# A change to a kernel

A Trainium2 kernel in Tile for eight cores. Each change is traced through the code before it is run; then its result is given, and at the end why.

## The inputs

From the reference program:

~~~python
kernel_name = 'mk_adaln_ffn_d1_seqx_r4_637a3e'
_drawn_inputs = setup_float32
def setup_float32(seed: int=0):
    np.random.seed(seed)
    _w = jnp.asarray
    def _rec_inputs():
        import jax
        import jax.numpy as jnp
        _rk = jax.random.key(0)
        x = -0.000125 + 0.9999 * jax.random.normal(jax.random.fold_in(_rk, 1), (32, 64, 256), jnp.float32)
        _lenS = 64 - jax.random.randint(jax.random.fold_in(_rk, 7), (32,), 0, max(1, 64 // 4) + 1, jnp.int32)
        _lenS2 = 64 - jax.random.randint(jax.random.fold_in(_rk, 8), (32,), 0, max(1, 64 // 4) + 1, jnp.int32)
        cond_1024 = jax.random.uniform(jax.random.fold_in(_rk, 11), (32, 256), jnp.float32, 0.0, 0.999927)
        return (x, cond_1024)
    x, cond_1024 = _rec_inputs()
    def _L0_cond_setup():
        import jax, jax.numpy as jnp
        import numpy as np
        DT = 0.001
        key = jax.random.key(0)
        k1, k2 = jax.random.split(key)
        inputs = jax.random.normal(k1, (16, 512, 256), dtype=jnp.float32)
        initial_state = jax.random.uniform(k2, (16, 256), dtype=jnp.float32)
        return {'inputs': inputs, 'initial_state': initial_state}
    _L0_cond_all = _L0_cond_setup()
    _L0_cond_in = {k: v for k, v in _L0_cond_all.items() if k in ()}
    del _L0_cond_all
    def _L0_ffn_setup():
        import jax, jax.numpy as jnp
        import numpy as np
        HID, FFN, E, K = (256, 1024, 8, 2)
        CAP_FACTOR = 1.25
        key = jax.random.key(0)
        k1, k2, k3, k4 = jax.random.split(key, 4)
        B, T = (4, 512)
        x = jax.random.normal(k1, (B, T, HID), dtype=jnp.float32)
        router_w = jax.random.normal(k2, (E, HID), dtype=jnp.float32) * 0.02
        w1 = jax.random.normal(k3, (E, HID, FFN), dtype=jnp.float32) * 0.02
        w2 = jax.random.normal(k4, (E, FFN, HID), dtype=jnp.float32) * 0.02
        return {'x': x, 'router_w': router_w, 'w1': w1, 'w2': w2}
    _L0_ffn_all = _L0_ffn_setup()
    _L0_ffn_in = {k: v for k, v in _L0_ffn_all.items() if k in ('router_w', 'w1', 'w2')}
    del _L0_ffn_all
    return {'x': x, 'cond_1024': cond_1024, 'L0_ffn_router_w': _L0_ffn_in['router_w'], 'L0_ffn_w1': _L0_ffn_in['w1'], 'L0_ffn_w2': _L0_ffn_in['w2']}
def setup_float32(seed=0):
    import zlib
    import numpy as np
    out = dict(_drawn_inputs(seed))
    spreads = {}
    factors = {}
    for name, (base, spread) in spreads.items():
        noise = np.random.default_rng([zlib.crc32(name.encode()), seed]).standard_normal(out[name].shape)
        drawn = base * np.exp(spread * noise) if base else spread * noise
        out[name] = jnp.asarray(drawn.astype(out[name].dtype))
    for name, factor in factors.items():
        out[name] = (out[name] * factor).astype(out[name].dtype)
    return out
def setup_inputs():
    return {k: jnp.asarray(v).astype(jnp.bfloat16) for k, v in setup_float32(0).items()}
~~~

## The kernel

This version passes the check below.

~~~python
import numpy as np
import ml_dtypes
import concourse.bass as bass
from concourse import mybir
from concourse.kernels.custom_comms import mesh
BF = mybir.dt.bfloat16
F32 = mybir.dt.float32
I32 = mybir.dt.int32
I8 = mybir.dt.int8
U32 = mybir.dt.uint32
ALU = mybir.AluOpType
ACT = mybir.ActivationFunctionType
AX = mybir.AxisListType
R = 8
J = 16
H = 256
F = 1024
CAP = 640
BIG = 2.0**100
EARLY = 64
OFF = 256
FIX = float(2**24)
RATE = float(np.float32(0.001)) * FIX
G = [list(range(R))]
def input_shard_spec():
    eight = ("core_a", "core_b", "hbm")
    return {
        "x": (eight, None, None),
        "cond_1024": (eight, None),
        "L0_ffn_w1": (eight, None, None),
        "L0_ffn_w2": (eight, None, None),
    }
def _bf(a):
    return np.ascontiguousarray(a.astype(ml_dtypes.bfloat16))
def _tables():
    p = np.arange(128)
    ident = np.eye(128)
    upper = p[:, None] <= p[None, :]
    iota_e = np.tile(np.arange(8), (128, 2))
    iota_j = np.tile(np.arange(1, J + 1) - OFF, (128, 8))
    mine = p[:, None] // J == np.arange(8)[None, :]
    before = p[None, :8] < p[:, None] // J
    token = np.stack([p + 1, p + 129], 1)
    tokens = np.tile(np.arange(1, 257), (128, 1))
    return _bf(np.concatenate([upper - OFF * ident, upper, iota_e, iota_j, mine, before, token, tokens], 1))
def kernel(tc, ins, outs):
    nc = tc.nc
    x, cond, rw = ins["x"], ins["cond_1024"], ins["L0_ffn_router_w"]
    w1, w2 = ins["L0_ffn_w1"], ins["L0_ffn_w2"]
    out = outs[0]
    ov = out.rearrange("(s g b) t h -> (b t) s g h", s=R, g=2)
    V, A, P, T, S = nc.vector, nc.scalar, nc.gpsimd, nc.tensor, nc.sync
    tables = _tables()
    t1 = nc.inline_tensor(tables, name="t1")
    with tc.sbuf_pool(name="sb", bufs=1) as sb, tc.psum_pool(name="ps", bufs=8) as ps:
        def bank(shape, dtype, name):
            return ps.tile(shape, dtype, name=name, tag="bank")
        xs = sb.tile([128, 2, H], BF, name="xs")
        c1 = sb.tile([128, tables.shape[1]], BF, name="c1")
        one = sb.tile([128, 128], BF, name="one")
        cr = sb.tile([128, H], BF, name="cr")
        w1s = sb.tile([128, 2, F], BF, name="w1s")
        w2s = sb.tile([128, 8, H], BF, name="w2s")
        cd = sb.tile([128, H], BF, name="cd")
        tri = sb.tile([128, 65], BF, name="tri")
        ind = sb.tile([128, 2, 65], BF, name="ind")
        ident = [sb.tile([128, 128], BF, name=f"ident{i}") for i in range(2)]
        rwt = [sb.tile([128, 2, 10], BF, name=f"rwt{i}") for i in range(2)]
        void = sb.tile([128, 10], BF, name="eight")
        toks = sb.tile([128, 9], F32, name="toks")
        A.preload_act_table(ACT.Gelu)
        V.memset(cr[:], 0.0)
        V.memset(one[:], 1.0)
        S.dma_start(out=xs[:], in_=x.rearrange("(g b) t h -> (b t) g h", b=2))
        A.dma_start(out=cd[:], in_=cond[:, :].unsqueeze(0).to_broadcast([32, 4, H]))
        S.dma_start(out=cr[0:R], in_=rw[:, :])
        A.dma_start(out=c1[:], in_=t1[:])
        third = ((0, 3), (3, 6), (6, 8))
        for a, b in third:
            S.dma_start(out=w1s[:, :, a * 128 : b * 128], in_=w1[0, :, a * 128 : b * 128].rearrange("(k p) f -> p k f", p=128))
        for a, b in third:
            S.dma_start(out=w2s[:, a:b], in_=w2[0, a * 128 : b * 128].rearrange("(k p) h -> p k h", p=128))
        V.memset(tri[:], 1.0)
        V.memset(toks[:], 0.0)
        V.memset(ind[:], 1000.0)
        for i in range(2):
            V.memset(ident[i][:], 1.0 - 2 * i)
            V.memset(rwt[i][:], (2 * i - 1) * BIG)
        V.memset(void[:, 0:8], 0.0)
        V.memset(void[:, 8:10], BIG / 256)
        def select(t, pattern, base, mult, op):
            P.affine_select(t, t, pattern, op, 0.0, base=base, channel_multiplier=mult)
        half = [slice(b * 64, b * 64 + 64) for b in range(2)]
        for b in range(2):
            select(tri[half[b]], [[1, 65]], -1, -1, ALU.is_ge)
        for b in range(2):
            select(ind[half[b]], [[-2, 2], [0, 65]], -b, 1, ALU.is_equal)
        for i in range(2):
            select(ident[i][:], [[-1, 128]], 0, 1, ALU.is_equal)
        upoff, upper = (c1[:, i * 128 : (i + 1) * 128] for i in range(2))
        ones = one[:]
        iota_e = c1[:, 256:272].rearrange("p (k e) -> p k e", k=2)
        iota_j = c1[:, 272:400].rearrange("p (e j) -> p e j", e=8)
        mine = c1[:, 400:408]
        before = c1[:, 408:416]
        token = c1[:, 416:418]
        tokens = c1[:, 418:674]
        xall = [sb.tile([128, R, H], BF, name=f"xall{g}") for g in range(2)]
        cntr = sb.tile([128, R, 2], BF, name="cntr")
        tokr = sb.tile([128, R, 9], F32, name="tokr")
        info = sb.tile([128, 3], BF, name="info")
        xr = [sb.tile([128, R, J], BF, name=f"xr{k}") for k in range(2)]
        sall = sb.tile([128, R, 256], BF, name="sall")
        pieces = ((0, 1), (1, 1), (2, 1), (3, 2), (5, 2), (7, 1))
        yall = [sb.tile([128, n, H], BF, name=f"yall{s}") for s, n in pieces]
        ysrc = [yall[i][:, s, :] for i, (s0, n) in enumerate(pieces) for s in range(n)]
        o = sb.tile([128, R, 2, H], BF, name="o")
        def expert(xr, early, gates):
            ht = sb.tile([128, 8, 128], BF, name="ht")
            groups = ((0, 2), (2, 2), (4, 2), (6, 1), (7, 1))
            h1 = [bank([128, fs, 128], F32, "h1") for f0, fs in groups]
            def up(i, k):
                f0, fs = groups[i]
                for f in range(fs):
                    fo = (f0 + f) * 128
                    T.matmul(h1[i][:, f, :], lhsT=w1s[:, k, fo : fo + 128], rhs=xr[k][:], start=k == 0 and f == 0, stop=k == 1 and f == fs - 1)
            for i, (f0, fs) in enumerate(groups):
                up(i, 0)
                up(i, 1)
                A.activation(ht[:, f0 : f0 + fs, :], h1[i][:], ACT.Gelu, scale=1000.0)
            early()
            gs = gates()
            ysend = sb.tile([128, H], BF, name="ysend")
            cut = (0, 96, H)
            y = [bank([128, cut[c + 1] - cut[c]], F32, "y") for c in range(2)]
            for f in range(8):
                for c in (1, 0):
                    T.matmul(y[c][:], lhsT=ht[:, f, :], rhs=w2s[:, f, cut[c] : cut[c + 1]], start=f == 0, stop=f == 7)
            A.mul(ysend[:, 0 : cut[1]], y[0][:], gs)
            V.tensor_tensor(out=ysend[:, cut[1] : H], in0=y[1][:], in1=gs.to_broadcast([128, H - cut[1]]), op=ALU.mult)
            return ysend
        def dispatch(stok, d):
            xsend = [sb.tile([128, 8, J], BF, name=f"xsend{k}") for k in range(2)]
            xt = [[bank([128, 4, J], F32, "xt") for h in range(2)] for k in range(2)]
            for g in (1, 0):
                for k in range(2):
                    for h in range(2):
                        T.matmul(xt[k][h][:], lhsT=stok[:, g, k * 128 : (k + 1) * 128], rhs=d[:, g, h * 4 : h * 4 + 4].rearrange("p e j -> p (e j)"), start=g == 1, stop=g == 0)
            for k in range(2):
                A.copy(xsend[k][:, 0:4], xt[k][0][:])
                V.tensor_copy(xsend[k][:, 4:8], xt[k][1][:])
            return xsend
        with tc.manual_schedule(engines={mybir.EngineType.PE, mybir.EngineType.DVE, mybir.EngineType.Activation}):
            with tc.collective(
                replica_groups=G, shared_outs=[xall[0][:], xall[1][:], cntr[:], tokr[:], info[:], xr[0][:], xr[1][:], *(y[:] for y in yall)], sems=3 + len(pieces)
            ) as cc:
                junk = bank([128, 128], F32, "junk")
                def warm(n):
                    for _ in range(n):
                        T.matmul(junk[:], lhsT=one[:], rhs=one[:], start=True, stop=True)
                lg = [bank([128, 10], F32, f"lg{g}") for g in range(2)]
                warm(18)
                for g in range(2):
                    T.matmul(lg[g][:], lhsT=one[:], rhs=void[:], start=True, stop=False)
                rx = sb.tile([128, 2, H], BF, name="rx")
                for g in range(2):
                    V.tensor_scalar(out=rx[:, g], in0=xs[:, g], scalar1=0.0, scalar2=None, op0=ALU.max)
                cum = [[bank([128, 2, 65], F32, f"cum{g}{b}") for b in range(2)] for g in range(2)]
                for g in range(2):
                    for k in range(2):
                        for b in range(2):
                            T.matmul(cum[g][b][:, k], lhsT=rx[half[b], g, k * 128 : (k + 1) * 128], rhs=tri[half[b]], start=k == 0, stop=False)
                for chunks in (((0, 0), (1, 1)), ((1, 0), (0, 1))):
                    for k in range(2):
                        for g, b in chunks:
                            T.matmul(cum[g][b][:, k], lhsT=cd[half[b], k * 128 : (k + 1) * 128], rhs=ind[half[b], g], start=False, stop=k == 1)
                warm(0)
                crt = bank([128, 2, R], F32, "crt")
                for k in range(2):
                    T.matmul(crt[:, k, :], lhsT=cr[:, k * 128 : (k + 1) * 128], rhs=ident[0][:, 0:R], start=True, stop=True)
                warm(5)
                st = sb.tile([128, 2, 128], BF, name="st")
                fl = sb.tile([128, 2, 2, 65], BF, name="fl")
                c24 = [sb.tile([128, 2, 2, 65], I32, name=f"c24_{g}") for g in range(2)]
                top = [c[:].bitcast(I8).rearrange("p b k (t q) -> p b k t q", q=4)[:, :, :, :, 3] for c in c24]
                for b in range(2):
                    V.tensor_scalar(out=c24[0][:, b], in0=cum[0][b][:], scalar1=RATE, scalar2=None, op0=ALU.mult)
                for b in (1, 0):
                    A.mul(c24[1][:, b], cum[1][b][:], RATE)
                for i in range(2):
                    A.mul(rwt[i][:, :, 0:8], crt[:], 1.0 - 2 * i)
                P.tensor_copy(fl[:, 1], top[1][:, 1])
                A.copy(fl[:, 0], top[1][:, 0])
                for b in range(2):
                    V.tensor_tensor(out=st[:, :, half[b]], in0=top[0][:, b, :, 1:65], in1=top[0][:, b, :, 0:64], op=ALU.subtract)
                cc.remote_dma_broadcast_einops(xall[0][0:EARLY], xs[0:EARLY, 0, :], remote_sem=cc.sems[2], repeat="R p c -> S p R c")
                stok = sb.tile([128, 2, H], BF, name="stok")
                stp = [bank([128, 2, 128], BF if g == 0 else F32, f"stp{g}") for g in range(2)]
                for i in range(2):
                    for k in range(2):
                        T.matmul(lg[1][half[1]], lhsT=fl[:, 1, k, 1 - i : 65 - i], rhs=rwt[i][:, k], start=False, stop=i == k == 1)
                for k in range(2):
                    T.matmul(lg[0][half[0]], lhsT=st[:, k, half[0]], rhs=rwt[0][:, k], start=False, stop=k == 1)
                for i in range(2):
                    for k in range(2):
                        T.matmul(lg[1][half[0]], lhsT=fl[:, 0, k, 1 - i : 65 - i], rhs=rwt[i][:, k], start=False, stop=i == k == 1)
                for k in range(2):
                    T.matmul(lg[0][half[1]], lhsT=st[:, k, half[1]], rhs=rwt[0][:, k], start=False, stop=k == 1)
                for k in range(2):
                    for i in range(2):
                        for b in (1, 0):
                            T.matmul(stp[1][half[b], k], lhsT=fl[:, b, k, 1 - i : 65 - i], rhs=ident[i][:], start=i == 0, stop=i == 1)
                for k in range(2):
                    T.transpose(stp[0][:, k, :], st[:, k, :], ident[0][:])
                warm(2)
                mx = sb.tile([128, 2, 8], F32, name="mx")
                mi = sb.tile([128, 2, 8], U32, name="mi")
                oh = [sb.tile([128, 16], BF, name=f"oh{g}") for g in range(2)]
                oha = [sb.tile([128, 16], BF, name=f"oha{g}") for g in range(2)]
                dm = sb.tile([128, 2, 1], F32, name="dm")
                th = sb.tile([128, 2, 1], F32, name="th")
                gate = sb.tile([128, 2, 2], F32, name="gate")
                og = sb.tile([128, 2, 16], BF, name="og")
                def onehot(out, index):
                    V.tensor_tensor(out=out[:].rearrange("p (k e) -> p k e", k=2), in0=iota_e, in1=index.unsqueeze(2).to_broadcast([128, 2, 8]), op=ALU.is_equal)
                for g in (1, 0):
                    V.max(mx[:, g, :], lg[g][:])
                for g in (1, 0):
                    V.max_index(mi[:, g, :], mx[:, g, :], lg[g][:])
                for g in (1, 0):
                    onehot(oha[g], mi[:, g, 0:2])
                P.tensor_tensor(out=dm[:], in0=mx[:, :, 0:1], in1=mx[:, :, 1:2], op=ALU.subtract)
                for g in (1, 0):
                    A.copy(stok[:, g], stp[g][:].rearrange("p k h -> p (k h)"))
                A.activation(th[:], dm[:], ACT.Tanh, scale=500.0)
                pos = [bank([128, 8], F32, f"pos{g}") for g in range(2)]
                d = sb.tile([128, 2, 8, J], BF, name="d")
                for g in (1, 0):
                    todo = [(ones, 1, k) for k in range(2) if g == 0] + [(upoff, g, k) for k in range(2)]
                    for i, (m, gg, k) in enumerate(todo):
                        T.matmul(pos[g][:], lhsT=m, rhs=oha[gg][:, k * 8 : k * 8 + 8], start=i == 0, stop=i == len(todo) - 1)
                warm(4)
                for g in (1, 0):
                    V.tensor_tensor(out=d[:, g], in0=iota_j, in1=pos[g][:].unsqueeze(2).to_broadcast([128, 8, J]), op=ALU.is_equal)
                ml = sb.tile([128, 2, 2], U32, name="ml")
                V.tensor_scalar(out=ml[:], in0=mi[:, :, 0:2], scalar1=7, scalar2=None, op0=ALU.bitwise_and)
                for g in range(2):
                    onehot(oh[g], ml[:, g])
                P.tensor_scalar(out=gate[:, :, 0:1], in0=th[:], scalar1=0.5, scalar2=0.5, op0=ALU.mult, op1=ALU.add)
                P.tensor_scalar(out=gate[:, :, 1:2], in0=th[:], scalar1=-0.5, scalar2=0.5, op0=ALU.mult, op1=ALU.add)
                for g in range(2):
                    P.tensor_tensor(
                        out=og[:, g].rearrange("p (k e) -> p k e", k=2), in0=oh[g][:].rearrange("p (k e) -> p k e", k=2), in1=gate[:, g].unsqueeze(2).to_broadcast([128, 2, 8]), op=ALU.mult
                    )
                xsend = dispatch(stok, d)
                for k in range(2):
                    cc.remote_dma_broadcast_einops(xr[k][:], xsend[k][:], remote_sem=cc.sems[(0, 8)[k]], rearrange="R p S j -> S p R j")
                ti = bank([128, 1], F32, "ti")
                for g in range(2):
                    T.matmul(ti[:], lhsT=d[:, g].rearrange("p e j -> p (e j)"), rhs=token[:, g : g + 1], start=g == 0, stop=g == 1)
                pp = bank([128, 2, 16], F32, "pp")
                T.matmul(pp[:, 0, :], lhsT=upper, rhs=oh[0][:], start=True, stop=True)
                T.matmul(pp[:, 1, :], lhsT=ones, rhs=oh[0][:], start=True, stop=False)
                T.matmul(pp[:, 1, :], lhsT=upper, rhs=oh[1][:], start=False, stop=True)
                cnt = bank([128, 24], F32, "cnt")
                for g in range(2):
                    T.matmul(cnt[:, 0:16], lhsT=ones, rhs=oh[g][:], start=g == 0, stop=g == 1)
                for i in range(4):
                    T.matmul(cnt[0:1, 16:24], lhsT=ones[:, 0:1], rhs=oha[i // 2][:, i % 2 * 8 : i % 2 * 8 + 8], start=i == 0, stop=i == 3)
                A.copy(toks[:, 0:1], ti[:])
                cnts = sb.tile([128, 16], BF, name="cnts")
                V.tensor_copy(cnts[:].rearrange("p (e k) -> p e k", k=2), cnt[:, 0:16].rearrange("p (k e) -> p e k", k=2))
                V.tensor_scalar(out=toks[0:1, 1:9], in0=cnt[0:1, 16:24], scalar1=float(J), scalar2=None, op0=ALU.is_gt)
                cc.remote_dma_broadcast_einops(cntr[:], cnts[:].rearrange("p (e k) -> p e k", k=2), remote_sem=cc.sems[1], rearrange="R p S k -> S p R k")
                cc.remote_dma_broadcast_einops(tokr[:], toks[:], remote_sem=cc.sems[1], repeat="R p c -> S p R c")
                pk = sb.tile([128, 2, 16], BF, name="pk")
                for g in range(2):
                    V.tensor_tensor(out=pk[:, g], in0=pp[:, g], in1=oh[g][:], op=ALU.mult)
                warm(8)
                inf = bank([128, 3, 8], F32, "inf")
                parts = [[og[:, g, k * 8 : k * 8 + 8] for g in range(2) for k in range(2)]] + [[pk[:, g, k * 8 : k * 8 + 8] for g in range(2)] for k in range(2)]
                for c, part in enumerate(parts):
                    for i, p in enumerate(part):
                        T.matmul(inf[:, c, :], lhsT=d[:, i * 2 // len(part)].rearrange("p e j -> p (e j)"), rhs=p, start=i == 0, stop=i == len(part) - 1)
                infm = sb.tile([128, 3, 8], F32, name="infm")
                V.tensor_tensor(out=infm[:], in0=inf[:], in1=mine.unsqueeze(1).to_broadcast([128, 3, 8]), op=ALU.mult)
                infs = sb.tile([128, 3, 1], BF, name="infs")
                with nc.allow_low_precision("one of the eight terms is not zero"):
                    V.reduce_sum(out=infs[:], in_=infm[:], axis=AX.X)
                cc.remote_dma_broadcast_einops(xall[0][EARLY:128], xs[EARLY:128, 0, :], remote_sem=cc.sems[2], repeat="R p c -> S p R c")
                cc.remote_dma_broadcast_einops(info[:], infs[:].rearrange("p c o -> p (c o)"), remote_sem=cc.sems[2], rearrange="R (S j) c -> S (R j) c", sizes={"j": J})
                cc.remote_dma_broadcast_einops(xall[1][:], xs[:, 1, :], remote_sem=cc.sems[3], repeat="R p c -> S p R c")
                for k in range(2):
                    cc.wait_inc(cc.sems[(0, 8)[k]], 16, acquire=[xr[k][:]])
                cc.wait_inc(cc.sems[1], 32, acquire=[cntr[:], tokr[:]])
                cc.wait_inc(cc.sems[2], 48, acquire=[info[:], xall[0][:]])
                rem = sb.tile([128, 2], F32, name="rem")
                def scatter(r):
                    V.tensor_scalar(out=sall[:, r], in0=tokens, scalar1=tokr[:, r, 0:1], scalar2=None, op0=ALU.is_equal)
                def room():
                    offr = sb.tile([128, 2, R], F32, name="offr")
                    off = sb.tile([128, 2, 1], F32, name="off")
                    V.tensor_tensor(out=offr[:], in0=cntr[:].rearrange("p r k -> p k r"), in1=before.unsqueeze(1).to_broadcast([128, 2, R]), op=ALU.mult)
                    V.reduce_sum(out=off[:], in_=offr[:], axis=AX.X)
                    V.tensor_scalar(out=rem[:], in0=off[:].rearrange("p k o -> p (k o)"), scalar1=-1.0, scalar2=float(CAP), op0=ALU.mult, op1=ALU.add)
                    V.tensor_scalar(out=rem[:], in0=rem[:], scalar1=0.0, scalar2=None, op0=ALU.max)
                    scatter(0)
                def gates():
                    fit = sb.tile([128, 2], F32, name="fit")
                    V.tensor_tensor(out=fit[:], in0=info[:, 1:3], in1=rem[:], op=ALU.is_le)
                    gs = sb.tile([128, 1], F32, name="gs")
                    V.scalar_tensor_tensor(out=gs[:], in0=fit[:, 0:1], scalar=fit[:, 1:2], in1=info[:, 0:1], op0=ALU.mult, op1=ALU.mult)
                    scatter(1)
                    return gs[:]
                flag = sb.tile([1, 1], I32, name="flag")
                ysend = expert(xr, room, gates)
                for r in range(2, R):
                    scatter(r)
                for i, (s0, n) in enumerate(pieces):
                    cc.remote_dma_broadcast_einops(
                        yall[i][:], ysend[s0 * J : (s0 + n) * J, :], remote_sem=cc.sems[min(3 + i, 7)], repeat="R (s j) h -> S (R j) s h", sizes={"j": J}
                    )
                cc.wait_inc(cc.sems[3], 32, acquire=[yall[0][:], xall[1][:]])
                for i in (1, 2, 3):
                    cc.wait_inc(cc.sems[3 + i], 16, acquire=[yall[i][:]])
                cc.wait_inc(cc.sems[7], 32, acquire=[yall[4][:], yall[5][:]])
            po = [[bank([128, n, H], F32, "po") for g in range(2)] for s0, n in pieces]
            def residual(i):
                s0, n = pieces[i]
                T.matmul(po[i][0][:], lhsT=ident[0][:], rhs=xall[0][:, s0 : s0 + n], start=True, stop=False)
            for i in range(4):
                residual(i)
            for i, (s0, n) in enumerate(pieces):
                for g in (1, 0):
                    for s in range(s0, s0 + n):
                        T.matmul(po[i][g][:, s - s0], lhsT=sall[:, s, g * 128 : (g + 1) * 128], rhs=ysrc[s], start=g == 1, stop=g == 1 or s == s0 + n - 1)
                if i in (3, 4):
                    residual(i + 1)
                V.tensor_tensor(out=o[:, s0 : s0 + n, 1], in0=po[i][1][:], in1=xall[1][:, s0 : s0 + n], op=ALU.add)
                if i == 4:
                    with nc.allow_low_precision("a sum of up to 64 ones, in an integer"):
                        V.reduce_sum(out=flag[:], in_=tokr[0:1, :, 1:9], axis=AX.XY)
                A.copy(o[:, s0 : s0 + n, 0], po[i][0][:])
                S.dma_start(out=ov[:, s0 : s0 + n], in_=o[:, s0 : s0 + n])
            full = nc.values_load(flag[0:1, 0:1], min_val=0, max_val=64)
        with tc.If(full > 0):
            stall = sb.tile([128, R, 2, 2, 128], BF, name="stall")
            stmine = sb.tile([128, 2, 2, 128], BF, name="stmine")
            V.tensor_copy(stmine[:, 0], st[:])
            for b in range(2):
                V.tensor_tensor(out=stmine[:, 1, :, half[b]], in0=fl[:, b, :, 1:65], in1=fl[:, b, :, 0:64], op=ALU.subtract)
            mesh.tile_mesh_allgather_device(
                tc,
                stall[:].rearrange("p r g k t -> p r (g k t)"),
                stmine[:].rearrange("p g k t -> p (g k t)"),
                "R p f -> S p R f",
                replica_groups=G,
            )
            facts = sb.tile([128, 8, 2, 3], BF, name="facts")
            for g in range(2):
                V.tensor_tensor(out=facts[:, :, g, 0], in0=og[:, g, 0:8], in1=og[:, g, 8:16], op=ALU.add)
                for k in range(2):
                    V.tensor_copy(facts[:, :, g, 1 + k], pk[:, g, k * 8 : k * 8 + 8])
            factr = sb.tile([128, R, 2, 3], BF, name="factr")
            mesh.tile_mesh_alltoall_device(
                tc, factr[:].rearrange("p r g c -> p r (g c)"), facts[:].rearrange("p e g c -> p e (g c)"), replica_groups=G
            )
            run = sb.tile([128, R, 2], F32, name="run")
            V.memset(run[:, 0], float(CAP))
            for r in range(1, R):
                V.tensor_tensor(out=run[:, r], in0=run[:, r - 1], in1=cntr[:, r - 1], op=ALU.subtract)
            V.tensor_scalar(out=run[:], in0=run[:], scalar1=0.0, scalar2=None, op0=ALU.max)
            ga = sb.tile([128, R, 2], F32, name="ga")
            ok = sb.tile([128, R, 2, 2], F32, name="ok")
            V.tensor_tensor(out=ok[:], in0=factr[:, :, :, 1:3], in1=run[:].unsqueeze(2).to_broadcast([128, R, 2, 2]), op=ALU.is_le)
            V.tensor_tensor(out=ga[:], in0=ok[:, :, :, 0], in1=ok[:, :, :, 1], op=ALU.mult)
            V.tensor_tensor(out=ga[:], in0=ga[:], in1=factr[:, :, :, 0], op=ALU.mult)
            part = sb.tile([128, R, 2, H], BF, name="part")
            with tc.For_i(0, R, 2) as r0:
                hq = sb.tile([128, 8, 2, 2, 128], BF, name="hq")
                for f in range(8):
                    hp = bank([128, 2, 2, 128], F32, "hp")
                    for k in range(2):
                        T.matmul(hp[:], lhsT=w1s[:, k, f * 128 : f * 128 + 128], rhs=stall[:, bass.ds(r0, 2), :, k], start=k == 0, stop=k == 1)
                    A.activation(hq[:, f], hp[:], ACT.Gelu, scale=1000.0)
                for r in range(2):
                    for g in range(2):
                        yp = bank([128, H], F32, "yp")
                        for f in range(8):
                            T.matmul(yp[:], lhsT=hq[:, f, r, g], rhs=w2s[:, f], start=f == 0, stop=f == 7)
                        V.tensor_tensor(
                            out=part[:, bass.ds(r0 + r, 1), g], in0=yp[:].unsqueeze(1), in1=ga[:, bass.ds(r0 + r, 1), g : g + 1].to_broadcast([128, 1, H]), op=ALU.mult
                        )
            parts = sb.tile([128, R, 2, H], BF, name="parts")
            mesh.tile_mesh_alltoall_device(
                tc, parts[:].rearrange("p r g h -> p r (g h)"), part[:].rearrange("p r g h -> p r (g h)"), replica_groups=G
            )
            total = sb.tile([128, 2, H], F32, name="total")
            V.reduce_sum(out=total[:], in_=parts[:].rearrange("p r g h -> p g h r"), axis=AX.X)
            osend = sb.tile([128, 2, H], BF, name="osend")
            V.tensor_tensor(out=osend[:], in0=total[:], in1=xs[:], op=ALU.add)
            oall = sb.tile([128, R, 2, H], BF, name="oall")
            mesh.tile_mesh_allgather_device(
                tc, oall[:].rearrange("p r g h -> p r (g h)"), osend[:].rearrange("p g h -> p (g h)"), "R p f -> S p R f", replica_groups=G
            )
            S.dma_start(out=ov, in_=oall[:])
~~~

## The check

Each version is built for the chip and then run in the instruction-level simulator with its race detector on. The run must end, and the outputs must be finite and agree with the reference within bounds. A version can fail by a data race, a semaphore race, a deadlock, NaN or inf, wrong values, a read of memory that it has not written, or a refusal by the build. The simulator fills memory that was never written with NaN and refuses most reads of bytes that still belong to an earlier tile. Tile gives a tile its slot at its first write; tiles of one tag take their slots in the order in which the code first writes them, while other ready work may be reordered; a deadlock over slots is found when the kernel is built.

## Change 1, to the kernel above

~~~diff
--- before.py
+++ after.py
@@ -142,10 +142,10 @@
         def dispatch(stok, d):
             xsend = [sb.tile([128, 8, J], BF, name=f"xsend{k}") for k in range(2)]
             xt = [[bank([128, 4, J], F32, "xt") for h in range(2)] for k in range(2)]
-            for g in (1, 0):
+            for g in range(2):
                 for k in range(2):
                     for h in range(2):
-                        T.matmul(xt[k][h][:], lhsT=stok[:, g, k * 128 : (k + 1) * 128], rhs=d[:, g, h * 4 : h * 4 + 4].rearrange("p e j -> p (e j)"), start=g == 1, stop=g == 0)
+                        T.matmul(xt[k][h][:], lhsT=stok[:, g, k * 128 : (k + 1) * 128], rhs=d[:, g, h * 4 : h * 4 + 4].rearrange("p e j -> p (e j)"), start=g == 0, stop=g == 1)
             for k in range(2):
                 A.copy(xsend[k][:, 0:4], xt[k][0][:])
                 V.tensor_copy(xsend[k][:, 4:8], xt[k][1][:])
@@ -170,7 +170,7 @@
                     for k in range(2):
                         for b in range(2):
                             T.matmul(cum[g][b][:, k], lhsT=rx[half[b], g, k * 128 : (k + 1) * 128], rhs=tri[half[b]], start=k == 0, stop=False)
-                for chunks in (((0, 0), (1, 1)), ((1, 0), (0, 1))):
+                for chunks in (((0, 0), (0, 1)), ((1, 0), (1, 1))):
                     for k in range(2):
                         for g, b in chunks:
                             T.matmul(cum[g][b][:, k], lhsT=cd[half[b], k * 128 : (k + 1) * 128], rhs=ind[half[b], g], start=False, stop=k == 1)
@@ -183,36 +183,32 @@
                 fl = sb.tile([128, 2, 2, 65], BF, name="fl")
                 c24 = [sb.tile([128, 2, 2, 65], I32, name=f"c24_{g}") for g in range(2)]
                 top = [c[:].bitcast(I8).rearrange("p b k (t q) -> p b k t q", q=4)[:, :, :, :, 3] for c in c24]
-                for b in range(2):
-                    V.tensor_scalar(out=c24[0][:, b], in0=cum[0][b][:], scalar1=RATE, scalar2=None, op0=ALU.mult)
-                for b in (1, 0):
-                    A.mul(c24[1][:, b], cum[1][b][:], RATE)
-                for i in range(2):
-                    A.mul(rwt[i][:, :, 0:8], crt[:], 1.0 - 2 * i)
+                V.tensor_scalar(out=c24[0][:, 0], in0=cum[0][0][:], scalar1=RATE, scalar2=None, op0=ALU.mult)
+                for g, b in ((0, 1), (1, 1), (1, 0)):
+                    A.mul(c24[g][:, b], cum[g][b][:], RATE)
+                A.copy(rwt[0][:, :, 0:8], crt[:])
                 P.tensor_copy(fl[:, 1], top[1][:, 1])
                 A.copy(fl[:, 0], top[1][:, 0])
                 for b in range(2):
                     V.tensor_tensor(out=st[:, :, half[b]], in0=top[0][:, b, :, 1:65], in1=top[0][:, b, :, 0:64], op=ALU.subtract)
+                V.tensor_scalar(out=rwt[1][:, :, 0:8], in0=crt[:], scalar1=-1.0, scalar2=None, op0=ALU.mult)
                 cc.remote_dma_broadcast_einops(xall[0][0:EARLY], xs[0:EARLY, 0, :], remote_sem=cc.sems[2], repeat="R p c -> S p R c")
                 stok = sb.tile([128, 2, H], BF, name="stok")
                 stp = [bank([128, 2, 128], BF if g == 0 else F32, f"stp{g}") for g in range(2)]
+                for b in range(2):
+                    for k in range(2):
+                        T.matmul(lg[0][half[b]], lhsT=st[:, k, half[b]], rhs=rwt[0][:, k], start=False, stop=k == 1)
                 for i in range(2):
                     for k in range(2):
-                        T.matmul(lg[1][half[1]], lhsT=fl[:, 1, k, 1 - i : 65 - i], rhs=rwt[i][:, k], start=False, stop=i == k == 1)
-                for k in range(2):
-                    T.matmul(lg[0][half[0]], lhsT=st[:, k, half[0]], rhs=rwt[0][:, k], start=False, stop=k == 1)
-                for i in range(2):
-                    for k in range(2):
-                        T.matmul(lg[1][half[0]], lhsT=fl[:, 0, k, 1 - i : 65 - i], rhs=rwt[i][:, k], start=False, stop=i == k == 1)
-                for k in range(2):
-                    T.matmul(lg[0][half[1]], lhsT=st[:, k, half[1]], rhs=rwt[0][:, k], start=False, stop=k == 1)
-                for k in range(2):
+                        for b in (1, 0):
+                            T.matmul(lg[1][half[b]], lhsT=fl[:, b, k, 1 - i : 65 - i], rhs=rwt[i][:, k], start=False, stop=i == k == 1)
+                for k in range(2):
+                    T.transpose(stp[0][:, k, :], st[:, k, :], ident[0][:])
+                def floors(k):
                     for i in range(2):
                         for b in (1, 0):
                             T.matmul(stp[1][half[b], k], lhsT=fl[:, b, k, 1 - i : 65 - i], rhs=ident[i][:], start=i == 0, stop=i == 1)
-                for k in range(2):
-                    T.transpose(stp[0][:, k, :], st[:, k, :], ident[0][:])
-                warm(2)
+                floors(0)
                 mx = sb.tile([128, 2, 8], F32, name="mx")
                 mi = sb.tile([128, 2, 8], U32, name="mi")
                 oh = [sb.tile([128, 16], BF, name=f"oh{g}") for g in range(2)]
@@ -223,24 +219,27 @@
                 og = sb.tile([128, 2, 16], BF, name="og")
                 def onehot(out, index):
                     V.tensor_tensor(out=out[:].rearrange("p (k e) -> p k e", k=2), in0=iota_e, in1=index.unsqueeze(2).to_broadcast([128, 2, 8]), op=ALU.is_equal)
-                for g in (1, 0):
-                    V.max(mx[:, g, :], lg[g][:])
-                for g in (1, 0):
-                    V.max_index(mi[:, g, :], mx[:, g, :], lg[g][:])
-                for g in (1, 0):
-                    onehot(oha[g], mi[:, g, 0:2])
+                V.max(mx[:, 0, :], lg[0][:])
+                V.max_index(mi[:, 0, :], mx[:, 0, :], lg[0][:])
+                V.max(mx[:, 1, :], lg[1][:])
+                onehot(oha[0], mi[:, 0, 0:2])
+                V.max_index(mi[:, 1, :], mx[:, 1, :], lg[1][:])
+                onehot(oha[1], mi[:, 1, 0:2])
                 P.tensor_tensor(out=dm[:], in0=mx[:, :, 0:1], in1=mx[:, :, 1:2], op=ALU.subtract)
-                for g in (1, 0):
+                for g in range(2):
                     A.copy(stok[:, g], stp[g][:].rearrange("p k h -> p (k h)"))
                 A.activation(th[:], dm[:], ACT.Tanh, scale=500.0)
                 pos = [bank([128, 8], F32, f"pos{g}") for g in range(2)]
                 d = sb.tile([128, 2, 8, J], BF, name="d")
-                for g in (1, 0):
-                    todo = [(ones, 1, k) for k in range(2) if g == 0] + [(upoff, g, k) for k in range(2)]
-                    for i, (m, gg, k) in enumerate(todo):
-                        T.matmul(pos[g][:], lhsT=m, rhs=oha[gg][:, k * 8 : k * 8 + 8], start=i == 0, stop=i == len(todo) - 1)
+                for k in range(2):
+                    T.matmul(pos[0][:], lhsT=upoff, rhs=oha[0][:, k * 8 : k * 8 + 8], start=k == 0, stop=k == 1)
+                for k in range(2):
+                    T.matmul(pos[1][:], lhsT=ones, rhs=oha[0][:, k * 8 : k * 8 + 8], start=k == 0, stop=False)
+                floors(1)
+                for k in range(2):
+                    T.matmul(pos[1][:], lhsT=upoff, rhs=oha[1][:, k * 8 : k * 8 + 8], start=False, stop=k == 1)
                 warm(4)
-                for g in (1, 0):
+                for g in range(2):
                     V.tensor_tensor(out=d[:, g], in0=iota_j, in1=pos[g][:].unsqueeze(2).to_broadcast([128, 8, J]), op=ALU.is_equal)
                 ml = sb.tile([128, 2, 2], U32, name="ml")
                 V.tensor_scalar(out=ml[:], in0=mi[:, :, 0:2], scalar1=7, scalar2=None, op0=ALU.bitwise_and)
~~~

### Trace

1. The diff, hunk by hunk.
 - `dispatch`: the `xt` accumulation runs g=0 then g=1, with `start` and `stop` swapped. It touches the four `xt` banks.
 - `chunks`: the order of the `cd` matmuls into the four `cum` banks changes.
 - c24/rwt: `c24[0][:, 1]` moves from Vector to Scalar, `rwt[0]` becomes a Scalar copy, and `rwt[1]` moves to Vector after `st`. Both rwt writers read bank `crt`.
 - lg/stp: `lg[0]` now precedes `lg[1]`, the transposes into `stp[0]` come before `stp[1]`, `stp[1]` is split into `floors(0)` and `floors(1)`, and `warm(2)` goes.
 - max/pos: the Vector order is g=0 first, the `stok` copies are g=0 first, and `pos[1]` now carries the `ones` term over group 0. `floors(1)` sits inside the `pos[1]` group, and `d` is written g=0 first.

2. `xt`. For xt[0][0] the two writes are g=0 (`start=g == 0`) and g=1 (`stop=g == 1`). The sweep is g outermost, then k, then h, so every bank gets its start before its accumulation, and each `xt[k][h]` has its own bank. The first reads of `stok[:, 0]` and `d[:, 0]` follow their writers in program order. Closed.

3. `cum`. Does a start clear a neighbour's partial sum? For cum[0][0] the rx matmul at k=0 has `start=True`, clearing the bank's bits and filling columns [0, 0:65]. The k=1 matmul has start False and lands on clear bits in columns [1, 0:65], so it overwrites. The `cd` matmuls then add with `start=False`. The new chunks visit (0,0),(0,1) for k=0,1 and then (1,0),(1,1). Each of the four pairs still gets k=0 and k=1 once, with stop at k=1.
 Row tiles: b=0 uses rows 0-63 and b=1 rows 64-127. The Trainium skill's PSUM page warns that different row tiles must not write one bank at the same time. Bank cum[g][b] only ever receives row tile b, in both the rx and the cd loops, so neighbouring matmuls on different row tiles hit different banks. That closes it.

4. c24. Vector writes `c24[0][:, 0]` from cum[0][0]. Scalar writes `A.mul(c24[g][:, b], cum[g][b][:], RATE)` for (0,1), (1,1), (1,0). The union is all four halves. Readers: `st[:, :, half[0]]` needs the Vector half, and `st[:, :, half[1]]` needs the Scalar half through the bitcast view `top[0]`. Is the cross-engine read ordered? Tile tracks dependencies by tile access, and `top` is a view of the same tile, so a semaphore goes from Scalar to Vector.
 Value: 2^24 times cum/1000, where cum is about 1000·cond plus a relu sum of tens, so the integer is a little above 2^24 at most and its top byte is 0 or 1. The scaling expression and output dtype are unchanged, and both engines compute in fp32. Any conversion difference is about one unit of 2^24 and matters only within that distance of an integer. Closed, with a very small residue.

5. rwt. `A.copy(rwt[0][:, :, 0:8], crt[:])` equals a multiply by 1.0. Vector's `scalar1=-1.0` equals the old `1.0 - 2 * 1`. Columns 8:10 still hold -BIG and +BIG from the memset. Both engines read bank `crt`: could they collide? The PSUM page says two engines on one bank and quadrant raise a collision, reads against reads included. Tile's bank-level tracking serializes any same-bank pair of two engines within a tensor, so Vector's read waits for Scalar's. A PSUM source with a bf16 SBUF destination is legal for both.

6. lg. Each `lg[g]` opens with the `void` matmul, `start=True`, over 128 partitions. The later writes are `start=False` on `half[b]`, 64 partitions being two whole quadrants, with bits set by the first. lg[0]: b=0 k=0,1, then b=1 k=0,1. lg[1]: i=0 k=0 b=1,0, and so on up to i=1 k=1, stop. That gives four adds per half as before, using `fl` shifted 1 then 0 against +rw and -rw. All contractions are 128 rows, so no row-tile clash arises. Complete before `V.max` by data dependency.

7. stp. In `floors(0)`: i=0 b=1 start, b=0 start, i=1 b=1, b=0. The start for b=0 clears quadrants 0-1 only, leaving b=1's bits in quadrants 2-3. `floors(1)` starts again and clears the bits of the whole bank in those quadrants. Are the k=0 columns lost? Only bits are cleared, not data, and k=0 is already finished. No other matmul writes stp[1] between. `stp[0]` is written only by transposes, which overwrite, and each 128-column row has even length and an aligned start. Scalar copies `stp[1]` only after `floors(1)`, which is traced earlier than the copy? In the text, the `A.copy(stok[:, g], ...)` lines come BEFORE the `floors(1)` call.

8. Consequence of that order. Trace order is: `floors(0)`, the Vector block, then `for g in range(2): A.copy(stok[:, g], stp[g][:]...)`, then `pos`, and only then `floors(1)`. Tile derives dependencies from access history as instructions are traced. The Scalar copy of `stp[1][:]`, [128, 2, 128], therefore depends on `floors(0)` alone. It reads `stp[1][:, 1, :]`, 128 fp32 columns that nobody has written under that tile.
 `floors(1)` then becomes a write after that read and waits for the copy, so no reordering rescues it: Tensor and Scalar are in `manual_schedule`, and the write is ordered behind the read as WAR. Is there another writer of k=1 before? `stp[1]` appears as an output only inside `floors`. The slot is a former bank, such as a `cum` bank, which held [128, 2, 65] fp32, so columns 128-255 of the new tile were at most partly written, and by an earlier tile.

9. What the copy meets. The simulator refuses a read of bytes that still belong to an earlier tile and holds NaN in bytes never written. Columns 128-129 of the slot hold the old tile's data if it was a `cum` bank, and 130-255 were never written. The read is illegal before any value propagates. If it were let through, `stok[:, 1, 128:256]` would carry NaN into `xt[1]`. The read of unwritten bytes comes first.

10. Remaining places. `pos[0]` = upoff over oha[0]. `pos[1]` = ones over oha[0], two matmuls, start at k=0, then upoff over oha[1], stop at k=1. Slots are thus numbered g=0 first. Consumers (`ti`, `inf`, `xt`) all use `d`, so the renumbering is consistent, and the count test against J is order-free. `floors(1)` inside the group is in another bank. Closed.
 Bank slots: junk, lg×2, cum×4 and crt make 8. stp0, stp1, pos0 and pos1 take four of the five released by the c24 and rwt reads, and the later `xt` wait only on earlier-traced readers. No slot cycle.
 Vector order: each `max` precedes its `max_index`, and each `max_index` its `onehot`. Closed. The lost `warm(2)` wrote only `junk`, which nobody reads.

11. Forecast. The reorderings of `cum`, `lg`, `pos` and `xt` hold, as do the moved engines. The split of `stp[1]` does not: `A.copy(stok[:, 1], ...)` is traced before `floors(1)` fills columns k=1, and this is certain on every schedule. The first failure should be the refused read of unwritten or earlier-tile PSUM bytes; NaN is the second possibility.

Verdict before the run: it reads memory that it has not written, or goes out of bounds (chance of passing: 4 in 100).

### Result

The version read memory that it had not written, or went out of bounds.

~~~text
concourse.bass_interp.WorkerFailure: Worker process crashed during simulation: 2 (exit code 1), 4 (exit code 1), 6 (exit code 1), 7 (exit code 1), 8 (exit code 1)
Worker 2 raised RuntimeError: Attempt to read data for psum tensor stp1_234 (id: 10) accessed memory that's potentially conflicting with
- cum00_189 (line 57, id: 4)
(The other workers' errors are in this exception's `raised`, and on stderr.)
~~~

## Trying a fix

Step 8 found it. The message shows worker 2's read of `stp1_234` (id 10) meeting bytes of `cum00_189` (id 4): the `stok[:, 1]` copy precedes `floors(1)`. The repair must copy after it; moving only that copy keeps the split.

~~~diff
--- before.py
+++ after.py
@@ -227,6 +227,5 @@
                 onehot(oha[1], mi[:, 1, 0:2])
                 P.tensor_tensor(out=dm[:], in0=mx[:, :, 0:1], in1=mx[:, :, 1:2], op=ALU.subtract)
-                for g in range(2):
-                    A.copy(stok[:, g], stp[g][:].rearrange("p k h -> p (k h)"))
+                A.copy(stok[:, 0], stp[0][:].rearrange("p k h -> p (k h)"))
                 A.activation(th[:], dm[:], ACT.Tanh, scale=500.0)
                 pos = [bank([128, 8], F32, f"pos{g}") for g in range(2)]
@@ -237,4 +236,5 @@
                     T.matmul(pos[1][:], lhsT=ones, rhs=oha[0][:, k * 8 : k * 8 + 8], start=k == 0, stop=False)
                 floors(1)
+                A.copy(stok[:, 1], stp[1][:].rearrange("p k h -> p (k h)"))
                 for k in range(2):
                     T.matmul(pos[1][:], lhsT=upoff, rhs=oha[1][:, k * 8 : k * 8 + 8], start=False, stop=k == 1)
~~~

Both column blocks of `stp[1]` are now written before Scalar reads them, and `dispatch` still follows that copy. `stp[1]` holds its bank slightly longer, but `pos` and `xt` can take banks released by earlier readers, so no slot cycle appears. The `Tanh` activation now precedes the copy and needs only `dm`. The remaining risk is a fault in the moved `c24` conversion or the new group order that the refused read hid; it looks small. Chance of passing: 90 in 100.

The patched version passed the check.

The pass confirms that reading `stp[1]` after `floors(1)` cures the fault in the simulator; the patched version was not run on a chip. Scalar's copy into `stok[:, 1]` now waits for `floors(1)`, which is the order that was missing, and comes after the `Tanh`. Calling `floors(1)` before the copy loop would also serve, but would take it out of the `pos[1]` group.

## Why change 1 failed

The deciding rule has two parts: Tile orders a read only behind writes already traced, and the stated check refuses a read of bytes that still belong to an earlier tile. Before the change, all eight matmuls into `stp[1]` stood ahead of the copies. A chip would be harmed too: by the code, half of `stok[:, 1]` would come from stale PSUM and feed the `dispatch` matmuls.

The trace in hindsight. The forecast was right. Step 8 decided it, and step 9 named the mechanism.

Step 4's bound holds: "cum is about 1000·cond plus a relu sum of tens, so the integer is a little above 2^24 at most and its top byte is 0 or 1". `tri` is selected at `base` -1, so column t sums t relu rows, up to 64. `ind` also picks one row of `cd`, giving 1000·cond. With cond at most 1 after the cast to bf16 and a relu sum of tens, scaling by `RATE` gives at most a few per cent above 2^24.

Step 10's slot account holds too: the c24 and rwt reads release the four `cum` banks and `crt`, `stp` and `pos` take four of these, and the four `xt` tiles take the fifth and banks whose accesses are all traced earlier. The pass of the patched version shows the other reorderings, taken together, to be sound in the simulator; none was tested alone.

To carry over. When a tile's fill is split and one part is moved later, check that every read that covers bytes of the moved part is traced after that part, since Tile orders a read only behind writes already traced.
